# A change to a kernel

A Trainium2 kernel in Tile for eight cores. Each change is traced through the code before it is run; then its result is given, and at the end why.

## The inputs

From the reference program:

~~~python
kernel_name = 'mk_sandwich_d1_jaxref_r8_cef3d3'
~~~

The reference program's inputs, by name, type and shape, before any split over the cores:

~~~text
L0_attn_u: bfloat16 [16, 256, 128]
L0_attn_k: bfloat16 [128, 1024]
L0_attn_skip: bfloat16 [128]
L0_ffn_ew: bfloat16 [6, 3]
L0_ffn_act_w: bfloat16 [6]
L0_ffn_We: bfloat16 [20, 128, 128]
L0_ffn_be: bfloat16 [20, 128]
L0_ffn_Wq: bfloat16 [6, 128, 128]
L0_ffn_Wk: bfloat16 [6, 128, 128]
L0_ffn_Wv: bfloat16 [6, 128, 128]
L0_ffn_Wo: bfloat16 [6, 128, 128]
L0_ffn_ln_g: bfloat16 [128]
L0_ffn_ln_b: bfloat16 [128]
~~~

## The kernel

This version passes the check below.

~~~python
import numpy as np
from concourse import mybir
from concourse.masks import make_identity
F32 = mybir.dt.float32
BF = mybir.dt.bfloat16
F16 = mybir.dt.float16
AX = mybir.AxisListType
OP = mybir.AluOpType
AF = mybir.ActivationFunctionType
NL = 6
QSRC, KSRC, VSRC, EQ, EK, EV = [], [], [], [], [], []
_l = 0
for _c in range(NL):
    _n = min(_c + 1, 5)
    QSRC.append(_c - 1)
    KSRC.append(_c - _n)
    VSRC.append(_c - _n + _n // 2)
    EQ.append(_l + _n - 1)
    EK.append(_l)
    EV.append(_l + _n // 2)
    _l += _n
USED = sorted(set(EQ + EK + EV))
def input_shard_spec():
    return {"L0_attn_u": (("core_a", "core_b", "hbm"), None, None)}
def _tables():
    s = np.arange(128)[:, None].astype(np.float64)
    f = np.arange(128)[None, :].astype(np.float64)
    th = 2 * np.pi * (4 * f + 1) * s / 512.0
    fwd = np.concatenate([np.cos(th), np.sin(th)], axis=1)
    inv = np.concatenate([np.cos(th).T, np.sin(th).T], axis=1) / 128.0
    mask = np.zeros((128, 2))
    mask[(np.arange(128) // 16) % 2 == 0, 0] = 1.0
    mask[(np.arange(128) // 16) % 2 == 1, 1] = 1.0
    return (np.ascontiguousarray(fwd, dtype=np.float32), np.ascontiguousarray(inv, dtype=np.float32),
            np.ascontiguousarray(mask, dtype=np.float32))
def kernel(tc, ins, outs):
    nc = tc.nc
    out = outs[0]
    u, kin, skip = ins["L0_attn_u"], ins["L0_attn_k"], ins["L0_attn_skip"]
    V, S, G, PE = nc.vector, nc.scalar, nc.gpsimd, nc.tensor
    fwd_np, inv_np, mask_np = _tables()
    with (
        tc.sbuf_pool(name="const", bufs=1) as cp,
        tc.sbuf_pool(name="work", bufs=2) as wp,
        tc.psum_pool(name="ps", bufs=3) as pm,
        tc.psum_pool(name="pss", bufs=5) as pss,
    ):
        def ct(shape, dt, name):
            return cp.tile(shape, dt, name=name)
        def ps(dt=F32, n=512):
            return pm.tile([128, n], dt, name="m")
        ub = ct([128, 4, 128], BF, "ub")
        kb, skb = ct([128, 256], BF, "kb"), ct([128, 128], BF, "skb")
        fwd_d, inv_d, mask_d = (nc.inline_tensor(t, n) for t, n in ((fwd_np, "dft_fwd"), (inv_np, "dft_inv"), (mask_np, "head_mask")))
        fwd, inv = ct([128, 2, 128], F32, "fwd"), ct([128, 2, 128], F32, "inv")
        wqb, wkb, wvb, wob = (ct([128, NL, 128], BF, n) for n in ("wqb", "wkb", "wvb", "wob"))
        web = ct([128, 20, 128], BF, "web")
        sc_in = ct([128, 24], BF, "sc_in")
        mask = ct([128, 2], F32, "mask")
        beb = ct([20, 128], BF, "beb")
        gbc, bbc = ct([128, 128], BF, "gbc"), ct([128, 128], BF, "bbc")
        we = ins["L0_ffn_We"]
        up = u.rearrange("b (t p) d -> p (b t) d", p=128)
        nc.sync.dma_start(out=ub[:, 0:2, :], in_=up[:, 0:2, :])
        nc.sync.dma_start(out=kb[:], in_=kin[:, 0:256])
        nc.sync.dma_start(out=fwd[:], in_=fwd_d[:, :].rearrange("p (a b) -> p a b", a=2))
        nc.sync.dma_start(out=ub[:, 2:4, :], in_=up[:, 2:4, :])
        nc.sync.dma_start(out=skb[:], in_=skip[:].partition_broadcast(128))
        nc.sync.dma_start(out=sc_in[:, 0:18], in_=ins["L0_ffn_ew"][:, :].rearrange("a b -> (a b)").partition_broadcast(128))
        nc.sync.dma_start(out=sc_in[:, 18:24], in_=ins["L0_ffn_act_w"][:].partition_broadcast(128))
        nc.sync.dma_start(out=inv[:], in_=inv_d[:, :].rearrange("p (a b) -> p a b", a=2))
        nc.sync.dma_start(out=web[:, 0:7, :], in_=we[0:7].rearrange("e d f -> d e f"))
        nc.sync.dma_start(out=wqb[:], in_=ins["L0_ffn_Wq"].rearrange("e d f -> d e f"))
        nc.sync.dma_start(out=wkb[:], in_=ins["L0_ffn_Wk"].rearrange("e d f -> d e f"))
        nc.sync.dma_start(out=wvb[:], in_=ins["L0_ffn_Wv"].rearrange("e d f -> d e f"))
        nc.sync.dma_start(out=beb[:], in_=ins["L0_ffn_be"][:, :])
        nc.sync.dma_start(out=mask[:], in_=mask_d[:, :])
        nc.sync.dma_start(out=web[:, 8:20, :], in_=we[8:20].rearrange("e d f -> d e f"))
        nc.sync.dma_start(out=wob[:], in_=ins["L0_ffn_Wo"].rearrange("e d f -> d e f"))
        nc.sync.dma_start(out=gbc[:], in_=ins["L0_ffn_ln_g"][:].partition_broadcast(128))
        nc.sync.dma_start(out=bbc[:], in_=ins["L0_ffn_ln_b"][:].partition_broadcast(128))
        ET = mybir.EngineType
        order = tc.manual_schedule(engines={ET.PE, ET.Activation, ET.DVE, ET.Pool})
        order.__enter__()
        nc.scalar.preload_act_table_set("natural_log_exp_and_others")
        id32, idb, idh = ct([128, 128], F32, "id32"), ct([128, 128], BF, "idb"), ct([128, 128], F16, "idh")
        warm = ct([128, 512], BF, "warm")
        V.memset(warm[:], 0.0)
        make_identity(nc, id32[:])
        eps = ct([128, 2], F32, "eps")
        V.memset(eps[:, 0:1], 1e-5)
        V.memset(eps[:, 1:2], 1e-6)
        vh = []
        for i in range(4):
            h = ct([128, 2, 8, 33], F16, f"vh{i}")
            V.memset(h[:, :, :, 32:33], 1.0)
            vh.append(h)
        def sps():
            return pss.tile([128, 2, 256], F32, name="s")
        def warm_up(n, x=None):
            x = sps()[:].rearrange("p a b -> p (a b)") if x is None else x
            for _ in range(n):
                PE.matmul(x[:, 0:512], lhsT=warm[:, 0:128], rhs=warm[:], start=True, stop=True)
        warm_up(5)
        V.tensor_copy(idb[:], id32[:])
        V.tensor_copy(idh[:], id32[:])
        def stats(srcs):
            n = len(srcs)
            st = wp.tile([128, n, 6], F32, name="ln_st", bufs=4)
            mv = wp.tile([128, n, 2], F32, name="ln_mv", bufs=4)
            for i, s in enumerate(srcs):
                V.bn_stats(st[:, i, :], s)
            for i in range(n):
                V.bn_aggr(mv[:, i, :], st[:, i, :])
            return mv
        def stats_steps(src):
            st = wp.tile([128, 1, 6], F32, name="ln_st", bufs=4)
            mv = wp.tile([128, 1, 2], F32, name="ln_mv", bufs=4)
            V.bn_stats(st[:, 0, :], src)
            yield
            V.bn_aggr(mv[:, 0, :], st[:, 0, :])
            return mv
        def rstd_start(mv, i_eps, n):
            l = wp.tile([128, n], F32, name="rs_l", bufs=4)
            r = wp.tile([128, n], F32, name="rs_r", bufs=4)
            S.activation(l[:], mv[:, :, 1], AF.Ln, bias=eps[:, i_eps:i_eps + 1])
            S.activation(r[:], l[:], AF.Exp, scale=-0.5)
            return r
        def newton(mv, r, i_eps, n, split=False):
            v = wp.tile([128, n], F32, name="rs_v")
            a = wp.tile([128, n], F32, name="rs_a")
            r2 = wp.tile([128, n], F32, name="rs_r2")
            V.tensor_scalar(v[:], mv[:, :, 1], 1e-6 if i_eps else 1e-5, -0.5, OP.add, OP.mult)
            yield
            V.tensor_tensor(a[:], r[:], r[:], OP.mult)
            if split:
                yield
            V.tensor_tensor(a[:], a[:], v[:], OP.mult)
            if split:
                yield
            V.scalar_tensor_tensor(r2[:], a[:], 1.5, r[:], OP.add, OP.mult)
            return r2
        kT = ct([128, 2, 128], F32, "kT")
        p = ps(BF, 1024)
        for t in range(2):
            PE.transpose(p[:, t * 128:(t + 1) * 128], kb[:, t * 128:(t + 1) * 128], idb[:])
        xn = ct([128, 2, 2, 128], F32, "xn")
        def first_norm(b):
            mv = stats([ub[:, 2 * b + t, :] for t in range(2)])
            yield
            r = rstd_start(mv, 0, 2)
            yield
            r = yield from newton(mv, r, 0, 2, split=b == 1)
            if b == 0:
                for t in range(2):
                    V.tensor_scalar(xn[:, b, t, :], ub[:, 2 * b + t, :], mv[:, t, 0:1], r[:, t:t + 1], OP.subtract, OP.mult)
            else:
                yield
                nmr = wp.tile([128, 2], F32, name="nmr")
                V.scalar_tensor_tensor(nmr[:], mv[:, :, 0], -1.0, r[:], OP.mult, OP.mult)
                for t in range(2):
                    S.activation(xn[:, b, t, :], ub[:, 2 * b + t, :], AF.Identity, scale=r[:, t:t + 1], bias=nmr[:, t:t + 1])
        def steps(g, n):
            for _ in range(n):
                next(g, None)
        first = [first_norm(0), first_norm(1)]
        steps(first[0], 2)
        warm_up(1)
        V.tensor_copy(kT[:].rearrange("p t d -> p (t d)"), p[:, 0:256])
        steps(first[0], 9)
        steps(first[1], 1)
        kc, ks = sps(), sps()
        PE.matmul(ks[:, 0, :], lhsT=fwd[:, 1, :], rhs=kT[:], start=True, stop=True)
        PE.matmul(kc[:, 0, :], lhsT=fwd[:, 0, :], rhs=kT[:], start=True, stop=True)
        kf = ct([128, 5, 128], F32, "kfilt")
        S.copy(kf[:, 1, :], ks[:, 0, 0:128])
        V.tensor_tensor(kf[:, 0, :], kc[:, 0, 0:128], skb[:], OP.add)
        steps(first[1], 1)
        V.tensor_tensor(kf[:, 2, :], kc[:, 0, 128:256], kf[:, 1, :], OP.add)
        V.tensor_tensor(kf[:, 4, :], ks[:, 0, 128:256], kf[:, 0, :], OP.subtract)
        steps(first[1], 2)
        V.tensor_scalar(kf[:, 3, :], kf[:, 4, :], -1.0, None, OP.mult)
        steps(first[1], 1)
        sc = ct([128, 24], F32, "sc")
        G.tensor_copy(sc[:], sc_in[:])
        ew = sc[:, 0:18].rearrange("p (c j) -> p c j", j=3)
        sq, so = ct([128, NL], F32, "sq"), ct([128, NL], F32, "so")
        G.tensor_tensor(sq[:], ew[:, :, 0], ew[:, :, 1], OP.mult)
        G.tensor_scalar(sq[:], sq[:], 0.25, None, OP.mult)
        G.tensor_tensor(so[:], ew[:, :, 2], sc[:, 18:24], OP.mult)
        wix = {e: i for i, e in enumerate(USED)}
        Aq, Akv = ct([128, NL, 128], F32, "Aq"), ct([128, NL, 2, 128], F32, "Akv")
        Ak, Av = Akv[:, :, 0, :], Akv[:, :, 1, :]
        Bn, Wo = ct([128, NL, 128], F32, "Bn"), ct([128, NL, 128], F32, "Wo")
        def composite(c, p=None):
            p = ps() if p is None else p
            for j, (e, w) in enumerate(((EQ[c], wqb), (EK[c], wkb), (EV[c], wvb))):
                PE.matmul(p[:, j * 128:(j + 1) * 128], lhsT=weT[:, wix[e], :], rhs=w[:, c, :], start=True, stop=True)
            def evac():
                S.copy(Akv[:, c, :, :].rearrange("p a b -> p (a b)"), p[:, 128:384])
                S.activation(Aq[:, c, :], p[:, 0:128], AF.Identity, scale=sq[:, c:c + 1])
            return evac, p
        def bn_weight(c):
            G.tensor_scalar(Bn[:, c, :], web[:, EQ[c], :], ew[:, c, 0:1], None, OP.mult)
        def wo_weight(c):
            G.tensor_scalar(Wo[:, c, :], wob[:, c, :], so[:, c:c + 1], None, OP.mult)
        x0 = ct([128, 2, 2, 128], F32, "x0")
        X = [[], []]
        def forward(b, i):
            x = sps()
            PE.matmul(x[:, 0, :], lhsT=fwd[:, i, :], rhs=xn[:, b, :, :], start=True, stop=True)
            S.copy(x0[:, b, i, :], x[:, 0, 0:128])
            X[b].append(x[:, 0, :].rearrange("p (t d) -> p t d", t=2))
            for n, f in ((i, 2 + i), (2 + i, 4 - 2 * i)):
                G.tensor_tensor(qx[n][:, b, :], x0[:, b, i, :], kf[:, f, :], OP.mult)
        def product(b, i, x, f):
            V.tensor_tensor(pr[i][:, b, :, :], X[b][x], kf[:, f, :].unsqueeze(1).to_broadcast([128, 2, 128]), OP.mult)
        def combine(E, b, i):
            d, op = ((pa, OP.subtract), (pb, OP.add))[i]
            E.tensor_tensor(d[:, b, :, :], pr[2 * i][:, b, :, :], pr[2 * i + 1][:, b, :, :], op)
        yp, y_bank = {}, []
        def inverse_1(b):
            if b == 0:
                yp[b, 1], yp[b, 0] = sps()[:, 0, 0:128], ps()[:, 0:128]
            else:
                x = sps()
                y_bank.append(x)
                yp[b, 1], yp[b, 0] = x[:, 0, 0:128], x[:, 0, 128:256]
            for n, (i, x) in enumerate(((0, 0), (1, 2), (0, 1), (1, 3))):
                PE.matmul(yp[b, 1], lhsT=inv[:, i, :], rhs=qx[x][:, b, :], start=n == 0, stop=False)
        def inverse_2(b, ts=(1, 0)):
            for t in ts:
                for i, x in ((0, pa), (1, pb)):
                    PE.matmul(yp[b, t], lhsT=inv[:, i, :], rhs=x[:, b, t, :], start=t == 0 and i == 0, stop=i == 1)
        pr = [ct([128, 2, 2, 128], F32, f"pr{i}") for i in range(4)]
        qx = [ct([128, 2, 128], F32, f"qx{i}") for i in range(4)]
        pa, pb = ct([128, 2, 2, 128], F32, "pa"), ct([128, 2, 2, 128], F32, "pb")
        PROD = ((0, 0, 0), (2, 0, 1), (1, 1, 1), (3, 1, 0))
        weT = ct([128, len(USED), 128], BF, "weT")
        def we_transpose(i0, n):
            p = ps(BF, 1024)
            for j, e in enumerate(USED[i0:i0 + n]):
                PE.transpose(p[:, j * 128:(j + 1) * 128], web[:, e, :], idb[:])
            return lambda: S.copy(weT[:, i0:i0 + n, :].rearrange("p a b -> p (a b)"), p[:, 0:128 * n])
        forward(0, 0)
        forward(0, 1)
        we_evac = we_transpose(0, 7)
        for q in PROD:
            product(0, *q)
        we_evac()
        inverse_1(0)
        combine(V, 0, 0)
        combine(V, 0, 1)
        steps(first[1], 9)
        inverse_2(0, (0, 1))
        bq, bv, bn = ct([128, NL], F32, "bq"), ct([128, NL], F32, "bv"), ct([128, NL], F32, "bn")
        be0, beT = ct([128, NL], F32, "be0"), ct([128, 20], BF, "beT")
        x1, nn = ct([128, 4, 128], F32, "x1"), ct([128, 4, 128], F32, "nn")
        nT = {c: ct([128, 4, 128], F32, f"nT{c + 1}") for c in range(-1, NL)}
        def residual(b):
            if b == 0:
                src = [yp[b, 0], yp[b, 1]]
            else:
                ys = ct([128, 2, 128], F32, "ys")
                S.copy(ys[:].rearrange("p t d -> p (t d)"), y_bank[0][:, 0, :])
                src = [ys[:, 1 - t, :] for t in range(2)]
                yield
            mv = stats(src)
            r = rstd_start(mv, 0, 2)
            yield
            yc = wp.tile([128, 2, 128], F32, name="yc")
            for t in range(2):
                (G if b else V).tensor_scalar(yc[:, t, :], src[t], mv[:, t, 0:1], None, OP.subtract)
            r = yield from newton(mv, r, 0, 2)
            for t in range(2):
                V.scalar_tensor_tensor(x1[:, 2 * b + t, :], yc[:, t, :], r[:, t:t + 1], ub[:, 2 * b + t, :], OP.mult, OP.add)
            yield
            mv = stats([x1[:, 2 * b + t, :] for t in range(2)])
            r = rstd_start(mv, 0, 2)
            yield
            r = yield from newton(mv, r, 0, 2)
            for t in range(2):
                V.tensor_scalar(nn[:, 2 * b + t, :], x1[:, 2 * b + t, :], mv[:, t, 0:1], r[:, t:t + 1], OP.subtract, OP.mult)
            yield
            p = ps()
            for t in range(2):
                PE.transpose(p[:, t * 128:(t + 1) * 128], nn[:, 2 * b + t, :], id32[:])
            yield
            S.copy(nT[-1][:, 2 * b:2 * b + 2, :], p[:, 0:256].rearrange("p (d t) -> p t d", t=2))
        kms, vls, cur, state = {}, {}, {}, {}
        def key_proj(c, b, p, o=0):
            p = p[:, o:o + 256]
            PE.matmul(p, lhsT=Ak[:, c, :], rhs=nT[KSRC[c]][:, 2 * b:2 * b + 2, :], start=True, stop=True)
            state["k", c, b] = p
        def key_copy(c, b):
            kf = ct([128, 256], F32, f"kf{c}{b}") if (c, b) == (1, 0) else wp.tile([128, 256], F32, name="kf")
            S.copy(kf[:], state["k", c, b])
            kms[c, b] = kf
        def key_mask(c, b):
            m = wp.tile([128, 2, 256], F32, name="km", bufs=4)
            for e in range(2):
                G.tensor_scalar(m[:, e, :], kms[c, b][:], mask[:, e:e + 1], None, OP.mult)
            kms[c, b] = m
        def key_evac(c, b):
            key_copy(c, b)
            if c:
                key_mask(c, b)
        def query_mask(t):
            qm = wp.tile([128, 2, 128], F32, name="qm")
            for e in range(2):
                V.tensor_scalar(qm[:, e, :], state[t]["qp"], bq[:, 0:1], mask[:, e:e + 1], OP.add, OP.mult)
            state[t]["qm"] = qm
        def val_proj(c, b, p, o=0):
            p = p[:, o:o + 256]
            for kt in range(2):
                PE.matmul(p[:, kt * 128:(kt + 1) * 128], lhsT=nT[VSRC[c]][:, 2 * b + kt, :], rhs=Av[:, c, :], start=True, stop=True)
            state["v", c, b] = p
        def val_evac(c, b):
            vf_ = wp.tile([128, 256], F32, name="vf_")
            S.copy(vf_[:], state["v", c, b])
            v4 = vf_[:].rearrange("p (s h d) -> p s h d", s=2, h=8)
            hi = vh[(2 * c + b) % 4]
            for kt in range(2):
                G.tensor_copy(hi[:, kt, :, 0:16], v4[:, kt, :, :])
                G.tensor_tensor(hi[:, kt, :, 16:32], v4[:, kt, :, :], hi[:, kt, :, 0:16], OP.subtract)
            vls[c, b] = hi
        def query(t, p):
            c, s = divmod(t, 4)
            PE.matmul(p[:, 256:384], lhsT=Aq[:, c, :], rhs=nT[c - 1][:, s, :], start=True, stop=True)
            state[t] = {"qp": p[:, 256:384]}
        def query_evac(t):
            if t < 4:
                query_mask(t)
                return
            qT = wp.tile([128, 128], F32, name="qT", bufs=3)
            V.tensor_scalar(qT[:], state[t]["qp"], bq[:, t // 4:t // 4 + 1], None, OP.add)
            state[t]["q"] = qT
        def scores(t, heads=range(4)):
            c, s = divmod(t, 4)
            st, m = state[t], kms[c, s // 2]
            for i in heads:
                if i == 0:
                    st["s"] = []
                    st["mx"] = wp.tile([128, 4, 2], F32, name="mx", bufs=4)
                    st["p"] = wp.tile([128, 8, 256], F16, name="pt", bufs=3)
                    st["pT"] = wp.tile([128, 16, 128], F16, name="pT", bufs=3)
                r = slice(32 * i, 32 * i + 32)
                x = pss.tile([128, 2, 256], F32, name="s")
                if t < 4:
                    for e in range(2):
                        PE.matmul(x[:, e, :], lhsT=st["qm"][r, e, :], rhs=m[r, :], start=True, stop=True)
                else:
                    PE.matmul(x[:], lhsT=st["q"][r, :], rhs=m[r, :, :], start=True, stop=True)
                st["s"].append(x)
        def rowmax(t, i):
            st = state[t]
            V.tensor_reduce(st["mx"][:, i, :], st["s"][i][:], AX.X, OP.max, negate=True)
        def expo(t, i):
            st = state[t]
            for e in range(2):
                S.activation(st["p"][:, 2 * i + e, :], st["s"][i][:, e, :], AF.Exp, bias=st["mx"][:, i, e:e + 1])
        def ptr(t, g):
            st = state[t]
            p = ps(F16, 1024)
            for j in range(8):
                h, kt = 4 * g + j // 2, j % 2
                PE.transpose(p[:, j * 128:(j + 1) * 128], st["p"][:, h, kt * 128:(kt + 1) * 128], idh[:])
            st["tp", g] = p
        def pevac(t, g, a=0, n=8):
            st = state[t]
            V.tensor_copy(st["pT"][:, 8 * g + a:8 * g + a + n, :].rearrange("p a b -> p (a b)"), st["tp", g][:, 128 * a:128 * (a + n)])
        def attnv(t, g):
            c, s = divmod(t, 4)
            st = state[t]
            v = vls[c, s // 2]
            if g == 0:
                st["av"] = ps()
            av = st["av"][:, 0:264].rearrange("p (h d) -> p h d", h=8)
            for h in range(4 * g, 4 * g + 4):
                for kt in range(2):
                    PE.matmul(av[:, h, :], lhsT=st["pT"][:, 2 * h + kt, :], rhs=v[:, kt, h, :], start=kt == 0, stop=kt == 1,
                              skip_group_check=True)
        def av_evac(t):
            st = state[t]
            st["avs"] = wp.tile([128, 8, 33], F32, name="av")
            S.copy(st["avs"][:].rearrange("p h d -> p (h d)"), st["av"][:, 0:264])
        def norm(t):
            for _ in norm_steps(t, G):
                pass
        def norm_steps(t, E):
            st = state[t]
            av = st["avs"]
            rs = wp.tile([128, 8, 1], F32, name="rs")
            if E is V:
                V.reciprocal(rs[:], av[:, :, 32:33])
                yield
            cx = wp.tile([128, 8, 16], F32, name="cx")
            E.tensor_tensor(cx[:], av[:, :, 0:16], av[:, :, 16:32], OP.add)
            if E is not V:
                V.reciprocal(rs[:], av[:, :, 32:33])
            yield
            E.tensor_tensor(cx[:], cx[:], rs[:].to_broadcast([128, 8, 16]), OP.mult)
            st["cx"] = cx
        def attnv_last(t, heads):
            st = state[t]
            v = vls[divmod(t // 2, 2)]
            if 0 in heads:
                st["av"] = ps()
                st["cx"] = wp.tile([128, 8, 16], F32, name="cx")
            av = st["av"][:, 0:136].rearrange("p (h d) -> p h d", h=8)
            for h in heads:
                for kt in range(2):
                    w = st["pT"][:, 2 * h + kt, :]
                    PE.matmul(av[:, h, :], lhsT=w, rhs=v[:, kt, h, 16:33], start=kt == 0, stop=False, skip_group_check=True)
                    PE.matmul(av[:, h, 0:16], lhsT=w, rhs=v[:, kt, h, 0:16], start=False, stop=kt == 1, skip_group_check=True)
        def norm_last(t):
            st = state[t]
            av = st["av"][:, 0:136].rearrange("p (h d) -> p h d", h=8)
            rs = wp.tile([128, 8, 1], F32, name="rsl")
            V.reciprocal(rs[:], av[:, :, 16:17])
            yield
            V.tensor_tensor(st["cx"][:], av[:, :, 0:16], rs[:].to_broadcast([128, 8, 16]), OP.mult)
        def ptr_half(t, i):
            st = state[t]
            p = pss.tile([128, 1024], F16, name="s")
            for j in range(4):
                h, kt = 2 * i + j // 2, j % 2
                PE.transpose(p[:, j * 128:(j + 1) * 128], st["p"][:, h, kt * 128:(kt + 1) * 128], idh[:])
            return lambda: V.tensor_copy(st["pT"][:, 4 * i:4 * i + 4, :].rearrange("p a b -> p (a b)"), p[:, 0:512])
        def ctxt(t, p):
            st = state[t]
            PE.transpose(p[:, 0:128], st["cx"][:].rearrange("p h d -> p (h d)"), id32[:])
            st["cp"] = p
        def ctx_tile(t):
            state[t]["cT"] = wp.tile([128, 128], F32, name="cT")
            return state[t]["cT"]
        def ctxt_evac(t):
            cT = ctx_tile(t)
            S.copy(cT[:], state[t]["cp"][:, 0:128])
        def node_a(t, p):
            c, s = divmod(t, 4)
            state[t]["np"] = p
            if c < NL - 1:
                PE.matmul(p[:, 0:128], lhsT=Bn[:, c, :], rhs=nT[c - 1][:, s, :], start=True, stop=False)
            else:
                PE.matmul(p[:, 0:128], lhsT=bn_rep[:], rhs=id32[:], start=True, stop=False)
                PE.matmul(p[:, 0:128], lhsT=nT[c - 1][:, s, :], rhs=Bn[:, c, :], start=False, stop=False)
        def node_b(t):
            c, p, cT = t // 4, state[t]["np"], state[t]["cT"]
            if c < NL - 1:
                PE.matmul(p[:, 0:128], lhsT=Wo[:, c, :], rhs=cT[:], start=False, stop=True)
            else:
                PE.matmul(p[:, 0:128], lhsT=cT[:], rhs=Wo[:, c, :], start=False, stop=True)
        def node(t, p):
            node_a(t, p)
            node_b(t)
        def node_evac(t):
            c, s = divmod(t, 4)
            if c < NL - 1:
                S.activation(nT[c][:, s, :], state[t]["np"][:, 0:128], AF.Identity, bias=bn[:, c:c + 1])
            elif s < 2:
                S.copy(nT[c][:, s, :], state[t]["np"][:, 0:128])
        NT = 4 * NL
        fins = [ct([128, 128], BF, f"fin{i}") for i in range(4)]
        every = [ct([128, 8, 2, 128], BF, f"every{i}") for i in range(2)]
        def tail(s):
            src = nT[NL - 1][:, s, :] if s < 2 else state[NT - 4 + s]["np"][:, 0:128]
            a = wp.tile([128, 128], F32, name="fa", bufs=4)
            mv = yield from stats_steps(src)
            yield
            r = rstd_start(mv, 1, 1)
            if s < 1:
                G.tensor_scalar(a[:], src, mv[:, 0, 0:1], r[:], OP.subtract, OP.mult)
                G.tensor_tensor(a[:], a[:], gbc[:], OP.mult)
                G.tensor_tensor(a[:], a[:], bbc[:], OP.add)
            else:
                V.scalar_tensor_tensor(a[:], src, mv[:, 0, 0:1], gbc[:], OP.subtract, OP.mult)
                yield
                V.scalar_tensor_tensor(a[:], a[:], r[:], bbc[:], OP.mult, OP.add)
            yield
            mv = yield from stats_steps(a[:])
            yield
            r = rstd_start(mv, 0, 1)
            if s < 1:
                G.tensor_scalar(a[:], a[:], mv[:, 0, 0:1], r[:], OP.subtract, OP.mult)
                G.tensor_tensor(fins[s][:], a[:], x1p[:, s, :], OP.add)
            else:
                V.tensor_scalar(a[:], a[:], mv[:, 0, 0:1], None, OP.subtract)
                yield
                V.scalar_tensor_tensor(fins[s][:], a[:], r[:], x1p[:, s, :], OP.mult, OP.add)
        tails = [tail(s) for s in range(4)]
        x1p = ct([128, 4, 128], F32, "x1p")
        def x1_rows(b, p):
            for q in range(2):
                for t in range(2):
                    PE.matmul(p[64 * t:64 * t + 64, 128 * q:128 * q + 128], lhsT=id32[:, q::2], rhs=x1[:, 2 * b + t, :],
                              start=True, stop=True)
            return lambda: S.copy(x1p[:, 2 * b:2 * b + 2, :].rearrange("p t d -> p (t d)"), p[:, 0:256])
        bat = [residual(0), residual(1)]
        steps(bat[0], 1)
        forward(1, 0)
        forward(1, 1)
        pbe = ps(BF, 1024)
        PE.transpose(pbe[:, 0:20], beb[:], idb[0:20, 0:20])
        S.copy(beT[:], pbe[:, 0:20])
        evac0, _ = composite(0)
        evac0()
        steps(bat[0], 2)
        pbias = ps()
        for c in range(NL):
            PE.matmul(pbias[:, c:c + 1], lhsT=wqb[:, c, :], rhs=beT[:, EQ[c]:EQ[c] + 1], start=True, stop=True)
            PE.matmul(pbias[:, 8 + c:9 + c], lhsT=wvb[:, c, :], rhs=beT[:, EV[c]:EV[c] + 1], start=True, stop=True)
        evac1, _ = composite(1)
        we_evac = we_transpose(7, len(USED) - 7)
        evac1()
        steps(bat[0], 1)
        for q in PROD[0:2]:
            product(1, *q)
        V.tensor_tensor(bq[:], pbias[:, 0:NL], sq[:], OP.mult)
        V.tensor_copy(bv[:], pbias[:, 8:8 + NL])
        bv3 = ct([128, NL, 3], BF, "bv3")
        for i in range(3):
            G.tensor_copy(bv3[:, :, i], bv[:])
            if i < 2:
                G.tensor_tensor(bv[:], bv[:], bv3[:, :, i], OP.subtract)
        we_evac()
        inverse_1(1)
        evac2, _ = composite(2)
        evac2()
        steps(bat[0], 2)
        for q in PROD[2:4]:
            product(1, *q)
        combine(G, 1, 1)
        combine(V, 1, 0)
        for c in range(3):
            wo_weight(c)
        steps(bat[0], 9)
        p0 = ps()
        PE.matmul(p0[:, 0:256], lhsT=Aq[:, 0, :], rhs=nT[-1][:, 0:2, :], start=True, stop=True)
        for t in range(2):
            state[t] = {"qp": p0[:, 128 * t:128 * t + 128]}
        p1 = ps()
        key_proj(0, 0, p1)
        query_mask(0)
        query_mask(1)
        key_evac(0, 0)
        evac3, pbn = composite(3)
        evac3()
        inverse_2(1, (1, 0))
        steps(bat[1], 2)
        for c in range(3, NL):
            wo_weight(c)
        scores(0)
        p2 = ps()
        val_proj(0, 0, p2)
        key_proj(1, 0, p2, 256)
        for c in range(NL):
            PE.matmul(pbn[:, 400 + 4 * c:403 + 4 * c], lhsT=wob[:, c, :], rhs=bv3[:, c, :], start=True, stop=True)
        rowmax(0, 0)
        expo(0, 0)
        bnp = ct([128, 4 * NL], F32, "bnp")
        S.copy(bnp[:].rearrange("p (c i) -> p c i", i=4)[:, :, 0:3],
               pbn[:, 400:400 + 4 * NL].rearrange("p (c i) -> p c i", i=4)[:, :, 0:3])
        steps(bat[1], 1)
        rowmax(0, 1)
        expo(0, 1)
        val_evac(0, 0)
        key_copy(1, 0)
        steps(bat[1], 1)
        rowmax(0, 2)
        expo(0, 2)
        rowmax(0, 3)
        expo(0, 3)
        scores(1, (0,))
        ptr(0, 0)
        pc = ps()
        warm_up(4, pc)
        evac4, _ = composite(4, pc)
        scores(1, (1, 2, 3))
        ptr(0, 1)
        steps(bat[1], 1)
        evac4()
        for c in range(NL):
            G.tensor_scalar(be0[:, c:c + 1], beT[:, EQ[c]:EQ[c] + 1], ew[:, c, 0:1], None, OP.mult)
        b3 = bnp[:].rearrange("p (c i) -> p c i", i=4)
        G.tensor_tensor(bn[:], b3[:, :, 0], b3[:, :, 1], OP.add)
        G.tensor_tensor(bn[:], bn[:], b3[:, :, 2], OP.add)
        G.tensor_tensor(bn[:], bn[:], so[:], OP.mult)
        G.tensor_tensor(bn[:], bn[:], be0[:], OP.add)
        pevac(0, 0)
        steps(bat[1], 2)
        tr = sps()[:].rearrange("p a b -> p (a b)")
        warm_up(1, tr)
        for t in range(2):
            PE.transpose(tr[:, t * 128:(t + 1) * 128], nn[:, 2 + t, :], id32[:])
        S.copy(nT[-1][:, 2:4, :], tr[:, 0:256].rearrange("p (d t) -> p t d", t=2))
        rowmax(1, 0)
        expo(1, 0)
        rowmax(1, 1)
        expo(1, 1)
        pevac(0, 1)
        p = ps()
        warm_up(2, p)
        query(2, p)
        query_evac(2)
        p = ps()
        key_proj(0, 1, p)
        key_evac(0, 1)
        rowmax(1, 2)
        for c in range(NL):
            bn_weight(c)
        attnv(0, 0)
        attnv(0, 1)
        evac5, _ = composite(5)
        ptr(1, 0)
        av_evac(0)
        rowmax(1, 3)
        expo(1, 2)
        expo(1, 3)
        evac5()
        pevac(1, 0)
        norm(0)
        bn_rep = ct([128, 128], F32, "bn_rep")
        todo = [lambda: key_mask(1, 0)]
        for t in range(1, NT - 1):
            prev = t > 0
            scores(t + 1)
            rowmax(t + 1, 0)
            for f in todo:
                f()
            todo = []
            if t == NT - 2:
                steps(tails[0], 1)
            ptr(t, 1)
            expo(t + 1, 0)
            if prev:
                ctxt(t - 1, ps())
                ctxt_evac(t - 1)
            rowmax(t + 1, 1)
            expo(t + 1, 1)
            pevac(t, 1)
            rowmax(t + 1, 2)
            p = ps()
            if t + 2 < NT:
                query(t + 2, p)
            if t % 2 == 0 and t // 2 + 2 < 2 * NL:
                cb = divmod(t // 2 + 2, 2)
                if cb in kms:
                    todo.append(lambda cb=cb: key_mask(*cb))
                else:
                    key_proj(*cb, p)
                    todo.append(lambda cb=cb: key_evac(*cb))
            elif t % 2 == 1 and (t + 1) // 2 < 2 * NL - 1 or t == NT - 4:
                cb = divmod((t + 2) // 2, 2) if t == NT - 4 else divmod((t + 1) // 2, 2)
                val_proj(*cb, p)
                todo.append(lambda cb=cb: val_evac(*cb))
            if t == NT - 3:
                todo.append(x1_rows(0, p))
            if prev:
                node(t - 1, p[:, 384:512])
            if t + 2 < NT:
                query_evac(t + 2)
            rowmax(t + 1, 3)
            expo(t + 1, 2)
            if t == NT - 2:
                expo(t + 1, 3)
                steps(tails[0], 2)
            node_evac(t - 1)
            attnv(t, 0)
            attnv(t, 1)
            av_evac(t)
            if t < NT - 2:
                expo(t + 1, 3)
                ptr(t + 1, 0)
                pevac(t + 1, 0)
                norm(t)
            if t == NT - 3:
                steps(tails[0], 2)
            if t == 6:
                G.tensor_copy(bn_rep[:], bn[:, NL - 1:NL].to_broadcast([128, 128]))
        t = NT - 1
        ptr(t, 0)
        pevac(t, 0)
        node_a(t, sps()[:].rearrange("p a b -> p (a b)"))
        h2 = ptr_half(t, 2)
        h3 = ptr_half(t, 3)
        h2()
        h3()
        steps(tails[0], 9)
        steps(tails[1], 1)
        nrm, nl = norm_steps(t - 1, V), norm_last(t)
        attnv_last(t, range(8))
        steps(nrm, 2)
        steps(tails[1], 1)
        steps(nl, 1)
        steps(nrm, 1)
        steps(nl, 1)
        steps(tails[1], 1)
        node_a(t - 1, ps())
        p, pl = (sps()[:].rearrange("p a b -> p (a b)") for _ in range(2))
        ctxt(t - 1, p)
        ctxt_evac(t - 1)
        ctxt(t, pl)
        ctxt_evac(t)
        node_b(t - 1)
        node_b(t)
        xrow = x1_rows(1, sps()[:].rearrange("p a b -> p (a b)"))
        steps(tails[1], 2)
        steps(tails[2], 1)
        steps(tails[1], 1)
        steps(tails[3], 1)
        steps(tails[2], 1)
        steps(tails[1], 1)
        steps(tails[3], 1)
        steps(tails[2], 1)
        steps(tails[1], 1)
        steps(tails[3], 1)
        xrow()
        for _ in range(6):
            steps(tails[2], 1)
            steps(tails[3], 1)
        order.__exit__(None, None, None)
        ov = out.rearrange("(r b) (p q) d -> p r b (q d)", r=8, q=2)
        with tc.collective(replica_groups=[list(range(8))], shared_outs=[e[:] for e in every], sems=2) as cc:
            incs = [0, 0]
            for i in range(4):
                b, q = divmod(i, 2)
                incs[b] += cc.remote_dma_broadcast_einops(every[b][:, :, q, :], fins[i][:],
                                                          remote_sem=cc.sems[b], repeat="R p f -> S p R f")
            for b in range(2):
                cc.wait_inc(cc.sems[b], incs[b], acquire=[every[b][:]])
        for b in range(2):
            (nc.sync if b else nc.gpsimd).dma_start(out=ov[:, :, b, :], in_=every[b][:].rearrange("p r q d -> p r (q d)"))
~~~

## The check

Each version is built for the chip and then run in the instruction-level simulator with its race detector on. The run must end, and the outputs must be finite and agree with the reference within bounds. A version can fail by a data race, a semaphore race, a deadlock, NaN or inf, wrong values, a read of memory that it has not written, or a refusal by the build. The simulator fills memory that was never written with NaN and refuses most reads of bytes that still belong to an earlier tile. Tile gives a tile its slot at its first write; tiles of one tag take their slots in the order in which the code first writes them, while other ready work may be reordered; a deadlock over slots is found when the kernel is built.

## Change 1, to the kernel above

~~~diff
--- before.py
+++ after.py
@@ -287,7 +287,7 @@
                 PE.transpose(p[:, t * 128:(t + 1) * 128], nn[:, 2 * b + t, :], id32[:])
             yield
             S.copy(nT[-1][:, 2 * b:2 * b + 2, :], p[:, 0:256].rearrange("p (d t) -> p t d", t=2))
-        kms, vls, cur, state = {}, {}, {}, {}
+        kms, vls, cur, state, xs = {}, {}, {}, {}, {}
         def key_proj(c, b, p, o=0):
             p = p[:, o:o + 256]
             PE.matmul(p, lhsT=Ak[:, c, :], rhs=nT[KSRC[c]][:, 2 * b:2 * b + 2, :], start=True, stop=True)
@@ -399,8 +399,15 @@
             if E is not V:
                 V.reciprocal(rs[:], av[:, :, 32:33])
             yield
-            E.tensor_tensor(cx[:], cx[:], rs[:].to_broadcast([128, 8, 16]), OP.mult)
-            st["cx"] = cx
+            if E is V:
+                E.tensor_tensor(cx[:], cx[:], rs[:].to_broadcast([128, 8, 16]), OP.mult)
+                st["cx"] = cx
+                return
+            E.scalar_tensor_tensor(cx[:], cx[:], so[:, t // 4:t // 4 + 1], rs[:].to_broadcast([128, 8, 16]), OP.mult, OP.mult)
+            st["cx"] = wp.tile([128, 2, 128], F16, name="cxh")
+            c2 = cx[:].rearrange("p h d -> p (h d)")
+            E.tensor_copy(st["cx"][:, 0, :], c2)
+            E.tensor_tensor(st["cx"][:, 1, :], c2, st["cx"][:, 0, :], OP.subtract)
         def attnv_last(t, heads):
             st = state[t]
             v = vls[divmod(t // 2, 2)]
@@ -434,20 +441,39 @@
         def ctx_tile(t):
             state[t]["cT"] = wp.tile([128, 128], F32, name="cT")
             return state[t]["cT"]
+        def ctxt_halves(t):
+            p, st = ps(F16, 1024), state[t]
+            for i in range(2):
+                PE.transpose(p[:, 128 * i:128 * i + 128], st["cx"][:, i, :], idh[:])
+            st["cT"] = wp.tile([128, 2, 128], F16, name="cTh")
+            S.copy(st["cT"][:].rearrange("p a b -> p (a b)"), p[:, 0:256])
         def ctxt_evac(t):
             cT = ctx_tile(t)
             S.copy(cT[:], state[t]["cp"][:, 0:128])
         def node_a(t, p):
             c, s = divmod(t, 4)
             state[t]["np"] = p
-            if c < NL - 1:
+            if (c, s) in xs:
+                for i in range(2):
+                    x, w = xs[c, s][:, i, :], web[:, EQ[c], :]
+                    if c < NL - 1:
+                        PE.matmul(p[:, 0:128], lhsT=w, rhs=x, start=i == 0, stop=False)
+                        continue
+                    if i == 0:
+                        PE.matmul(p[:, 0:128], lhsT=bn_rep[:], rhs=id32[:], start=True, stop=False)
+                    PE.matmul(p[:, 0:128], lhsT=x, rhs=w, start=False, stop=False)
+            elif c < NL - 1:
                 PE.matmul(p[:, 0:128], lhsT=Bn[:, c, :], rhs=nT[c - 1][:, s, :], start=True, stop=False)
             else:
                 PE.matmul(p[:, 0:128], lhsT=bn_rep[:], rhs=id32[:], start=True, stop=False)
                 PE.matmul(p[:, 0:128], lhsT=nT[c - 1][:, s, :], rhs=Bn[:, c, :], start=False, stop=False)
         def node_b(t):
             c, p, cT = t // 4, state[t]["np"], state[t]["cT"]
-            if c < NL - 1:
+            if t < NT - 2:
+                for i in range(2):
+                    x, w = cT[:, i, :], wob[:, c, :]
+                    PE.matmul(p[:, 0:128], lhsT=w if c < NL - 1 else x, rhs=x if c < NL - 1 else w, start=False, stop=i == 1)
+            elif c < NL - 1:
                 PE.matmul(p[:, 0:128], lhsT=Wo[:, c, :], rhs=cT[:], start=False, stop=True)
             else:
                 PE.matmul(p[:, 0:128], lhsT=cT[:], rhs=Wo[:, c, :], start=False, stop=True)
@@ -458,6 +484,11 @@
             c, s = divmod(t, 4)
             if c < NL - 1:
                 S.activation(nT[c][:, s, :], state[t]["np"][:, 0:128], AF.Identity, bias=bn[:, c:c + 1])
+                if t < NT - 6:
+                    x = xs[c + 1, s] = wp.tile([128, 2, 128], F16, name="xs", bufs=6)
+                    e0 = ew[:, c + 1, 0:1]
+                    G.tensor_scalar(x[:, 0, :], nT[c][:, s, :], e0, None, OP.mult)
+                    G.scalar_tensor_tensor(x[:, 1, :], nT[c][:, s, :], e0, x[:, 0, :], OP.mult, OP.subtract)
             elif s < 2:
                 S.copy(nT[c][:, s, :], state[t]["np"][:, 0:128])
         NT = 4 * NL
@@ -532,8 +563,6 @@
             product(1, *q)
         combine(G, 1, 1)
         combine(V, 1, 0)
-        for c in range(3):
-            wo_weight(c)
         steps(bat[0], 9)
         p0 = ps()
         PE.matmul(p0[:, 0:256], lhsT=Aq[:, 0, :], rhs=nT[-1][:, 0:2, :], start=True, stop=True)
@@ -548,8 +577,7 @@
         evac3()
         inverse_2(1, (1, 0))
         steps(bat[1], 2)
-        for c in range(3, NL):
-            wo_weight(c)
+        wo_weight(NL - 1)
         scores(0)
         p2 = ps()
         val_proj(0, 0, p2)
@@ -607,7 +635,7 @@
         key_proj(0, 1, p)
         key_evac(0, 1)
         rowmax(1, 2)
-        for c in range(NL):
+        for c in (0, NL - 1):
             bn_weight(c)
         attnv(0, 0)
         attnv(0, 1)
@@ -634,8 +662,7 @@
             ptr(t, 1)
             expo(t + 1, 0)
             if prev:
-                ctxt(t - 1, ps())
-                ctxt_evac(t - 1)
+                ctxt_halves(t - 1)
             rowmax(t + 1, 1)
             expo(t + 1, 1)
             pevac(t, 1)
~~~

### Trace

1. Hunks in order.
 - A dict `xs` is added.
 - `norm_steps`: the V branch is as before and returns. The G branch scales by `so` in a `scalar_tensor_tensor`, then writes a F16 pair into tag `cxh` (two slots).
 - `ctxt_halves` is new: one `m` PSUM tile of F16, two transposes, tag `cTh` (two slots).
 - `node_a` takes `xs` with raw `web`; `node_b` takes halves with raw `wob` for `t < NT - 2`.
 - `node_evac` writes tag `xs` (six slots) for `t < NT - 6`.
 - `wo_weight` is kept only for c=5, `bn_weight` only for c=0 and 5.
 - The loop calls `ctxt_halves(t - 1)` in place of `ctxt` plus `ctxt_evac`.

2. Do the two forms of `cx` meet the right readers? NT is 24. The loop runs t=1..22, so `ctxt_halves` sees 0..21. `norm(0)` precedes the loop, and `norm(t)` runs under `if t < NT - 2`, so 1..21; all use G and end with a [128,2,128] F16 `cx`. Tile 22 uses `norm_steps(t - 1, V)` and 23 uses `norm_last`, both F32 [128,8,16], read by the old `ctxt`. `node_b` splits at `t < NT - 2`, which is exactly 0..21. Every form meets its own reader.

3. Does the generator still step correctly for tile 22? `steps(nrm, 2)` runs the reciprocal, then the add up to the second yield. `steps(nrm, 1)` enters `if E is V`, multiplies, sets `st["cx"]` and returns; `next(g, None)` absorbs the end. `ctxt(t - 1, p)` comes later and finds the F32 tile.

4. Which tiles find `xs`? `node_evac(t)` writes for t=0..17, with key `(t//4 + 1, t%4)`: t=0 gives (1,0), t=15 gives (4,3), t=17 gives (5,1). So `node_a` takes `xs` for tiles 4..21. Tiles 0..3 use `Bn[:, 0, :]`, and 22, 23 use `Bn[:, 5, :]`. Those are the two slices that `for c in (0, NL - 1)` writes. No unwritten `Bn` slice is read. `Wo[:, 5, :]` is the only slice still read, by `node_b(22)` and `node_b(23)`, and `wo_weight(NL - 1)` writes it.

5. Is `web[:, EQ[c], :]` loaded? Running the header loop gives EQ = 0, 2, 5, 9, 14, 19. The loads cover 0..6 and 8..19; only entry 7 is never loaded, and it is not among these. `wob` is loaded whole.

6. Is the arithmetic the same? Before, `Bn` was `web` times `ew[:, c, 0:1]`. Now `e0 = ew[:, c + 1, 0:1]` for the consuming layer multiplies the input instead. `sc` is a copy of a `partition_broadcast`, so the scalar is equal on all partitions and commutes with the contraction. For `so` the scaling moves from `Wo` rows to `cx` on token partitions; `so` comes from the same broadcast rows. The index `t // 4` is at most 5 of 6 columns. `node_b` uses unscaled `wob`, so no factor is applied twice.

7. How much precision goes? The high half is F16 of the product; the low half is product minus high half, rounded to F16: about 22 bits unless the low part falls into the subnormal range, where the absolute error is near 3e-8. Weights stay the same BF16 values, with accumulation in FP32. Overflow would need values above 65504; `vh` already holds projections of these nodes in F16. The input distribution is not printed, so this stays a modest risk.

8. Are accumulation flags right? For c=1..4: `start=i == 0` on the first x matmul, then start=False, then `node_b` twice with stop at i=1. For c=5, s=0,1: `bn_rep` opens with start=True, the two x matmuls and two `node_b` matmuls accumulate. All write `p[:, 384:512]` in one bank. The query, key or value matmuls in that bank are complete groups issued earlier. The PSUM page of the Trainium skill says that a starting matmul clears the bits of the bank, not its data, so the earlier columns survive; nothing else starts in this bank between `node_a` and `node_b`. The x1_rows matmuls at t=21 also precede `node`.

9. Operand orientation: the non-last form is lhsT=w [d,f], rhs=x [d,token]; the last is lhsT=x, rhs=w. These match the old forms. The dtypes are BF16 with F16, both two-byte and neither FP32. The Trainium skill does not say that the two may not be paired.

10. Transposes: input F16, `idh` F16, output F16 `p[:, 128*i:...]`, unit step and even aligned runs, which the PSUM page allows. `S.copy` reads 256 F16 elements and writes SBUF, a legal read.

11. Is the G work legal? `E.scalar_tensor_tensor` on G reads `cx`, `so`, and a broadcast `rs`, all SBUF; the one in `node_evac` reads `nT` and `xs`, also SBUF. GpSimd never touches PSUM here. The argument order matches the V calls. Whether the builder takes this method on GpSimd is not shown by the printed code, which uses it only on V; the Trainium skill does not say that it is refused. The output is not an accumulator, so the low-precision accumulation check has no hold.

12. Slots and cycles. `xs`: written in `node_evac(t')`, read in `node_a(t'+4)`. When tile t' is written, tiles t'-3..t'-1 are live, four in all, under six slots. The seventh allocation, t'=6, waits for the `node_a(4)` read, issued before. `cxh(t)` is written at the end of trip t and read in trip t+1; `cTh` is read within its trip. G in trip t issues the `xs` writes after todo and before `norm(t)`. They wait for S on `np`, which waits for PE `node(t-1)`, which waits for `cTh`, hence `cxh(t-1)` written by G in the previous trip. At t=1, `norm(0)` precedes the loop. The chain goes back in program order only. `ctxt_halves` still takes its tile of tag `m` at the same place, once per trip, so the three slots rotate as before.

13. Ordering of new accesses: `xs` G-write to PE-read, `cxh` G to PE, `cTh` S to PE are tracked tile accesses, for which Tile makes the semaphores. The GPSIMD page warns only of reads from partitions another core wrote; here each core rereads its own partitions. The first `so` read in `norm(0)` follows its G write early in the code.

14. Space: new slots are 6×512 + 2×512 + 2×512 = 5120 bytes per partition; constants near 96 KiB and work tiles near 49 KiB stay well under 208 KiB.

15. Weighing: no unwritten slice, wrong slot or cycle was found. The riskiest new access is `node_a` reading `xs[c, s]` in place of `Bn`; `if (c, s) in xs` together with `for c in (0, NL - 1)` closes it. What remains is a refusal of `scalar_tensor_tensor` on GpSimd or of the BF16 and F16 pairing, then precision. The forecast is a pass.

Verdict before the run: it passes the check (chance of passing: 74 in 100).

### Result

The version was refused by the build.

~~~text
ValueError: I-662: Engine Pool is invalid for TensorScalarPtr instruction. Must be DVE. A scalar_tensor_tensor runs only on the Vector engine (DVE), and the compiler refuses the program. Use nc.vector.scalar_tensor_tensor
~~~

## Trying a fix

The message says that a `scalar_tensor_tensor` was issued on Pool, while only DVE may run that instruction. The change set it off at two places. `E.scalar_tensor_tensor(cx[:], ...)` in `norm_steps` follows the `if E is V` return, and `norm(t)` passes `G`, so it runs on Pool; `norm(0)` traces it before the loop. `G.scalar_tensor_tensor(x[:, 1, :], ...)` in `node_evac` is the same slip, reached for `t < NT - 6`. A repair can supply both products with operations that the passing kernel already issues on `G`. The context needs a product with `so`, then one with `rs`. The low half needs the scaled node in F32, from which the F16 high half is subtracted. Moving both to `V` would also be allowed, but would put new work into the DVE order between the `rowmax` and `pevac` calls; keeping them on `G` leaves the engine split of the change intact.

~~~diff
--- before.py
+++ after.py
@@ -404,5 +404,6 @@
                 st["cx"] = cx
                 return
-            E.scalar_tensor_tensor(cx[:], cx[:], so[:, t // 4:t // 4 + 1], rs[:].to_broadcast([128, 8, 16]), OP.mult, OP.mult)
+            E.tensor_scalar(cx[:], cx[:], so[:, t // 4:t // 4 + 1], None, OP.mult)
+            E.tensor_tensor(cx[:], cx[:], rs[:].to_broadcast([128, 8, 16]), OP.mult)
             st["cx"] = wp.tile([128, 2, 128], F16, name="cxh")
             c2 = cx[:].rearrange("p h d -> p (h d)")
@@ -488,6 +489,8 @@
                     x = xs[c + 1, s] = wp.tile([128, 2, 128], F16, name="xs", bufs=6)
                     e0 = ew[:, c + 1, 0:1]
-                    G.tensor_scalar(x[:, 0, :], nT[c][:, s, :], e0, None, OP.mult)
-                    G.scalar_tensor_tensor(x[:, 1, :], nT[c][:, s, :], e0, x[:, 0, :], OP.mult, OP.subtract)
+                    xf = wp.tile([128, 128], F32, name="xf")
+                    G.tensor_scalar(xf[:], nT[c][:, s, :], e0, None, OP.mult)
+                    G.tensor_copy(x[:, 0, :], xf[:])
+                    G.tensor_tensor(x[:, 1, :], xf[:], x[:, 0, :], OP.subtract)
             elif s < 2:
                 S.copy(nT[c][:, s, :], state[t]["np"][:, 0:128])
~~~

No `scalar_tensor_tensor` is left on `G`; the replacements use `tensor_scalar`, `tensor_copy` and `tensor_tensor`, each already issued there, and `val_evac` has the same F32 minus F16 into F16. The tag `xf` adds two slots of 512 bytes per partition, written and read on `G` alone, so it closes no cycle. The refusal may have hidden another fault: the pairing of BF16 weights with F16 halves in `PE.matmul`, or the accuracy of the halves. Both look acceptable, so a pass is more likely. Chance of passing: 79 in 100.

The patched version passed the check.

The run confirms that the build accepts the patched version and that it passes the check; it was not run on a chip. The patch cures the fault: both fused calls are gone and the scaling and F16 halves stay on `G`. It gives up the fused form, adding one `G` call to each `norm` on that engine and one to each `xs` write, and two `xf` slots. The two places were tested together, not apart. The run also settles the hidden risk of the forecast: the BF16 and F16 pairing builds, and the values agree within bounds.

## Why change 1 failed

An instruction must be issued on an engine that may run it; the build's message supplies the rule for this fused form. Before the change these lines kept to it: the `G` arm of `norm_steps` used only `tensor_tensor`, and `node_evac` issued nothing on `G`. Every fused call of that kind stood on `V`.

On a chip. The build refuses this version, so no program exists and nothing reaches a chip.

The trace in hindsight. Step 11 went wrong. It noted the telling fact, that the printed code uses the method "only on V", and then let the matter rest without any evidence that GpSimd takes it. Step 15 put that refusal first among what remained, yet forecast a pass.

The passing kernel gave a strong hint. In `residual` the engine switch `(G if b else V)` covers only `tensor_scalar`. In `tail`, the arm `s < 1` on `G` spends a `tensor_scalar` and two `tensor_tensor` calls where the `V` arm uses two fused ones. That pattern suggests the restriction; the message proves it.

The pairing of step 9 and the precision of step 7, the other doubts, did no harm: the patched version keeps both and passes. Step 12's order holds: `node_evac(t - 1)` precedes `norm(t)` as said, and the `xs` writes that it speaks of end with trip t = 18. Step 14's total of constants was estimated, not added; nothing turned on it.

To carry over. When a change gives GpSimd a fused two-operation instruction such as `scalar_tensor_tensor`, check that the engine accepts it; the message allows this one on the Vector engine only, and a kernel that uses it solely on `V` while spelling it out on `G` is a warning.
